# A change to a kernel

A Trainium2 kernel in Tile. Each change is traced through the code before it is run; then its result is given, and at the end why.

## The inputs

From the reference program:

~~~python
kernel_name = 'mk_gnn_ffn_d1_gnn_r8_42f988'
_drawn_inputs = setup_inputs
def setup_inputs(seed: int=0):
    np.random.seed(seed)
    _w = jnp.asarray
    def _rec_inputs():
        import jax
        import jax.numpy as jnp
        _gk = jax.random.key(seed)
        x = -0.0006008 + 1.001 * jax.random.normal(jax.random.fold_in(_gk, 1), (6250, 256), jnp.float32)
        src = jax.random.randint(jax.random.fold_in(_gk, 2), (100000,), 0, 6250, jnp.int32)
        dst = jax.random.randint(jax.random.fold_in(_gk, 3), (100000,), 0, 6250, jnp.int32)
        _o = jnp.argsort(dst, stable=True)
        src = src[_o]
        dst = dst[_o]
        return (x, src, dst)
    x, src, dst = _rec_inputs()
    def _L0_gnn_setup():
        import jax, jax.numpy as jnp
        import numpy as np
        N_NODES = 1250
        key = jax.random.key(seed)
        k1, k2, k3, k4 = jax.random.split(key, 4)
        h = jax.random.normal(k1, (N_NODES, 256), dtype=jnp.float32)
        edge_index = jax.random.randint(k2, (2, 40000), 0, N_NODES, dtype=jnp.int64)
        W = jax.random.normal(k3, (256, 512), dtype=jnp.float32) * (1.0 / np.sqrt(512.0))
        b = jax.random.normal(k4, (256,), dtype=jnp.float32) * 0.01
        return {'h': h, 'edge_index': edge_index, 'W': W, 'b': b}
    _L0_gnn_all = _L0_gnn_setup()
    _L0_gnn_in = {k: v for k, v in _L0_gnn_all.items() if k in ('W', 'b')}
    del _L0_gnn_all
    def _L0_ffn_setup():
        import jax, jax.numpy as jnp
        import numpy as np
        E = 8
        K = 2
        D = 256
        H = 512
        DOUT = 256
        EPS = 1e-05
        key = jax.random.key(seed)
        ks = jax.random.split(key, 9)
        s = 0.02
        return {'x': jax.random.normal(ks[0], (4, 1024, D), jnp.float32), 'gamma': 1.0 + 0.05 * jax.random.normal(ks[1], (D,), jnp.float32), 'beta': 0.05 * jax.random.normal(ks[2], (D,), jnp.float32), 'Wr': 0.01 * jax.random.normal(ks[3], (D, E), jnp.float32), 'br': jnp.zeros((E,), jnp.float32), 'W1': s * jax.random.normal(ks[4], (E, D, H), jnp.float32), 'b1': s * jax.random.normal(ks[5], (E, H), jnp.float32), 'W2': s * jax.random.normal(ks[6], (E, H, DOUT), jnp.float32), 'b2': s * jax.random.normal(ks[7], (E, DOUT), jnp.float32)}
    _L0_ffn_all = _L0_ffn_setup()
    _L0_ffn_in = {k: v for k, v in _L0_ffn_all.items() if k in ('gamma', 'beta', 'Wr', 'br', 'W1', 'b1', 'W2', 'b2')}
    del _L0_ffn_all
    return {'x': x, 'src': src, 'dst': dst, 'L0_gnn_W': _L0_gnn_in['W'], 'L0_gnn_b': _L0_gnn_in['b'], 'L0_ffn_gamma': _L0_ffn_in['gamma'], 'L0_ffn_beta': _L0_ffn_in['beta'], 'L0_ffn_Wr': _L0_ffn_in['Wr'], 'L0_ffn_br': _L0_ffn_in['br'], 'L0_ffn_W1': _L0_ffn_in['W1'], 'L0_ffn_b1': _L0_ffn_in['b1'], 'L0_ffn_W2': _L0_ffn_in['W2'], 'L0_ffn_b2': _L0_ffn_in['b2']}
def setup_inputs(seed=0):
    import zlib
    import numpy as np
    out = dict(_drawn_inputs(seed))
    spreads = {'L0_ffn_br': (0.0, 0.1)}
    factors = {'L0_gnn_b': 7.441,
     'L0_ffn_gamma': 7.443,
     'L0_ffn_beta': 6.444,
     'L0_ffn_b1': 8.0,
     'L0_ffn_b2': 5.237}
    for name, (base, spread) in spreads.items():
        noise = np.random.default_rng([zlib.crc32(name.encode()), seed]).standard_normal(out[name].shape)
        drawn = base * np.exp(spread * noise) if base else spread * noise
        out[name] = jnp.asarray(drawn.astype(out[name].dtype))
    for name, factor in factors.items():
        out[name] = (out[name] * factor).astype(out[name].dtype)
    return out
~~~

## The kernel

This version passes the check below. Parts that the changes do not touch are left out, as marked.

~~~python
from contextlib import ExitStack
import concourse.bass as bass
import concourse.tile as tile
from concourse import mybir
from concourse.masks import make_identity
from concourse._compat import with_exitstack
F32 = mybir.dt.float32
I32 = mybir.dt.int32
AF = mybir.ActivationFunctionType
ALU = mybir.AluOpType
AX = mybir.AxisListType
PSUM = bass.MemoryType.PSUM
DRAM = bass.MemoryType.DRAM
ET = mybir.EngineType
P = 128
EPS = 1e-5
C = 14
TB = 4
UB = 2
CW = 4
CAP = 64
BATCHES = (8, 8), (5, 5), (1, 2)
GB = 3
LATE = 40
XG = 28
RAW = 1
@with_exitstack
def gnn_ffn_kernel(ctx: ExitStack, tc: tile.TileContext, x, x_cols, src, dst, dst_next, gw, gw_t, gb, gb_cols, gamma, beta,
                   wr, br, w1, b1, w2, b2, out):
    nc = tc.nc
    N, D = x.shape
    NX, H = w1.shape[0], w1.shape[2]
    KD, KH = D // P, H // P
    NT = -(-N // P)
    TAIL = N - (NT - 1) * P
    EW = C * P
    W = src.shape[1]
    DZ = D + NX
    DA = DZ + 1
    HR = NT * P
    assert W == CW * sum(n for n, _ in BATCHES)
    SH = P
    HS = NX * SH + CAP
    XS = P + CAP
    SC = 2 * HS + XS * sum(n for _, n in BATCHES)
# ... lines 46 to 48 left out
    for n, tiles in BATCHES:
        B = Group()
        B.first, B.n, B.tiles = sum(b.n for b in batches), n, tiles
        B.at = HS + XS * sum(b.tiles for b in batches)
        B.row = batches[-1].end_row if batches else 0
        B.more_row = B.row + n * NX * SH
        B.end_row = B.more_row + XS * tiles
        B.left = n * NX * SH // (2 * P) + tiles
        batches.append(B)
    const = ctx.enter_context(tc.tile_pool(name="const", bufs=1))
    small = ctx.enter_context(tc.tile_pool(name="small", bufs=3))
    ps = ctx.enter_context(tc.tile_pool(name="ps", bufs=2, space=PSUM))
    dram = ctx.enter_context(tc.tile_pool(name="dram", bufs=1, space=DRAM))
    z_d = dram.tile([HR, DZ], F32, name="z_d")
    u_d = dram.tile([HR, DZ], F32, name="u_d")
    sums_d = [dram.tile([P, DA], F32, name=f"sums_d{i}") for i in range(2)]
    y_d = dram.tile([batches[-1].end_row, D], F32, name="y_d")
    AR = -(-(N + EW) // P)
    x1_d = dram.tile([N + P, D], F32, name="x1_d")
    PR = CAP * D // 4
    plan_d = dram.tile([-(-(N + P) // PR) * PR, 4], F32, name="plan_d")
    acc_d = dram.tile([AR * P, DA], F32, name="acc_d")
    ident = const.tile([P, P], F32, name="ident")
    make_identity(nc, ident)
    ones = const.tile([P, P], F32, name="ones")
    nc.vector.memset(ones, 1.0)
    before = const.tile([P, NX, NX], F32, name="before")
    cols = ps.tile([P, 2 * P], F32, name="cols", bufs=1)
    lane = const.tile([P, 1], F32, name="lane")
    col = cols[:, :P]
    upper = const.tile([P, P], F32, name="upper")
    fast_pools = ctx.enter_context(ExitStack())
    edges = fast_pools.enter_context(tc.tile_pool(name="edges", bufs=1))
    rstd_x = edges.tile([P, NT], F32, name="rstd_x")
    u_pools = fast_pools.enter_context(ExitStack())
    u_pool = u_pools.enter_context(tc.tile_pool(name="u", bufs=2))
    x_t = u_pool.tile([P, NT, KD, P], F32, name="x_t", bufs=1)
    gc = u_pool.tile([P, 2 * KD, DZ + NX], F32, name="gc", bufs=1)
    early_pools = ctx.enter_context(ExitStack())
    early = early_pools.enter_context(tc.tile_pool(name="early", bufs=2, side="right"))
    br_sb = const.tile([P, NX], F32, name="br_sb")
    gamma_sb = const.tile([P, KD], F32, name="gamma_sb")
    beta_sb = const.tile([P, KD], F32, name="beta_sb")
    wr_sb = const.tile([P, KD, NX], F32, name="wr_sb")
    gw_sb = early.tile([P, 2 * KD, DZ], F32, name="gw_sb", bufs=1)
    gw_rows = early.tile([P, KD, 2 * D], F32, name="gw_rows", bufs=1)
    gb_p = early.tile([P, KD], F32, name="gb_p", bufs=1)
# ... lines 96 to 103 left out
    nc.scalar.dma_start(beta_sb, beta)
    nc.scalar.dma_start(br_sb, bass.AP(tensor=br.tensor, offset=br.offset, ap=[[0, P], [1, NX]]))
    order = ctx.enter_context(ExitStack())
    order.enter_context(tc.manual_schedule(engines={ET.PE, ET.SP, ET.Pool, ET.DVE, ET.Activation}))
    ej = early.tile([P, NX, NX], I32, name="ej", bufs=1)
    nc.gpsimd.iota(ej, pattern=[[-1, NX], [1, NX]], base=0, channel_multiplier=0)
    coli = early.tile([P, 2 * P], I32, name="coli", bufs=1)
    nc.gpsimd.iota(coli, pattern=[[1, 2 * P]], base=0, channel_multiplier=0)
    lanei = early.tile([P, 1], I32, name="lanei", bufs=1)
    nc.gpsimd.iota(lanei, pattern=[[1, 1]], base=0, channel_multiplier=1)
    src_i = const.tile([P, W, C], I32, name="src_i")
    dst_i = const.tile([P, W, C], I32, name="dst_i")
    xg = [edges.tile([P, DA], F32, name=f"xg{i}") for i in range(XG)]
    def constants():
        for g in xg:
            nc.vector.memset(g[:, D:DZ], 0.0)
            nc.vector.memset(g[:, DZ:], 1.0)
        nc.vector.tensor_scalar(before, ej, 0.0, None, op0=ALU.is_lt)
        nc.scalar.activation(cols, coli, AF.Copy)
        nc.vector.tensor_copy(lane, lanei)
        nc.vector.tensor_scalar(upper, col, lane, None, op0=ALU.is_gt)
    def root(a, n, width):
        r = small.tile([P, width], F32, name="root")
        nc.scalar.activation(r[:, :n], a[:, :n], AF.Sqrt)
        return r
    def rsqrt(y, a, r, n, width):
        nc.vector.reciprocal(y[:, :n], r[:, :n])
        t = small.tile([P, width], F32, name="newton")
        nc.vector.tensor_mul(t[:, :n], y[:, :n], y[:, :n])
        nc.vector.tensor_mul(t[:, :n], t[:, :n], a[:, :n])
        nc.vector.tensor_scalar(t[:, :n], t[:, :n], -0.5, 1.5, op0=ALU.mult, op1=ALU.add)
        nc.vector.tensor_mul(y[:, :n], y[:, :n], t[:, :n])
    def statistics(mv, t):
        st = small.tile([P, 6], F32, name="st")
        nc.vector.bn_stats(st, t)
        nc.vector.bn_aggr(mv, st)
    def load_x(pool, name, t0, n, width, bufs):
        full = n - 1 if t0 + n == NT and TAIL < P else n
        xt = pool.tile([P, width, D], F32, name=name, bufs=bufs)
        if full < n:
            nc.vector.memset(xt[:, full, :], 0.0)
            nc.sync.dma_start(xt[:TAIL, full, :], x[(t0 + full) * P:N, :])
        step = 1 if t0 == 0 and width == TB else TB
        for i in range(0, full, step):
            m = min(step, full - i)
            nc.sync.dma_start(xt[:, i:i + m, :],
                              x[(t0 + i) * P:(t0 + i + m) * P, :].rearrange("(t p) d -> p t d", p=P))
        return xt
    def rows_of(d, t0, n):
        return d[t0 * P:(t0 + n) * P, :].rearrange("(t p) d -> p t d", p=P)
    rc = const.tile([P, KD, NX], F32, name="rc")
    router_b = const.tile([P, NX], F32, name="router_b")
    gb_r = const.tile([P, NX], F32, name="gb_r")
    def router_weights():
        wg = early.tile([P, KD, NX], F32, name="wg", bufs=1)
        for k in range(KD):
            nc.vector.tensor_scalar(wg[:, k, :], wr_sb[:, k, :], gamma_sb[:, k:k + 1], None, op0=ALU.mult)
        pr = ps.tile([P, NX], F32, name="py", bufs=1)
        for k in range(KD):
            nc.tensor.matmul(pr, ones, wg[:, k, :], start=(k == 0), stop=(k == KD - 1))
        for k in range(KD):
            nc.vector.scalar_tensor_tensor(rc[:, k, :], pr, -1.0 / D, wg[:, k, :], op0=ALU.mult, op1=ALU.add)
    def router_columns(h):
        pr = ps.tile([P, KD, NX], F32, name="py", bufs=1)
        for i in range(KD):
            for k in range(KD):
                nc.tensor.matmul(pr[:, i, :], gw_rows[:, k, h * D + i * P:h * D + (i + 1) * P], rc[:, k, :],
                                 start=(k == 0), stop=(k == KD - 1))
        nc.vector.tensor_copy(gw_sb[:, h * KD:(h + 1) * KD, D:], pr)
    def router_biases():
        wide = early.tile([P, 2, KD, P], F32, name="wide_b", bufs=1)
        nc.vector.tensor_copy(wide[:, 0], gb_p[:, :, None].to_broadcast([P, KD, P]))
        nc.vector.tensor_copy(wide[:, 1], beta_sb[:, :, None].to_broadcast([P, KD, P]))
        return wide
    def add_biases(wide):
        pr = ps.tile([P, 2, NX], F32, name="py", bufs=1)
        for j, w in ((0, rc), (1, wr_sb)):
            for k in range(KD):
                nc.tensor.matmul(pr[:, j, :], wide[:, j, k, :], w[:, k, :], start=(k == 0), stop=(k == KD - 1))
        nc.vector.tensor_copy(gb_r, pr[:, 0, :])
        nc.vector.tensor_tensor(router_b, pr[:, 1, :], br_sb, op=ALU.add)
    def center_weights(h):
        pc = ps.tile([P, DZ], F32, name="pm")
        for k in range(KD):
            nc.tensor.matmul(pc, ones, gw_sb[:, h * KD + k, :], start=(k == 0), stop=(k == KD - 1))
        for k in range(KD):
            nc.vector.scalar_tensor_tensor(gc[:, h * KD + k, :DZ], pc, -1.0 / D, gw_sb[:, h * KD + k, :],
                                           op0=ALU.mult, op1=ALU.add)
            if h == 0:
                nc.vector.tensor_copy(gc[:, k, DZ:], rc[:, k, :])
    def product(t, h):
        n = DZ if h else DZ + NX
        pz = ps.tile([P, n], F32, name=("ph", "pm")[t % 2])
        for k in range(KD):
            nc.tensor.matmul(pz, x_t[:, t, k, :], gc[:, h * KD + k, :n], start=(k == 0), stop=(k == KD - 1))
        return pz
    def z_statistics(A, some):
        if A.mv is None:
            A.mv = small.tile([P, 2 * TB, 2], F32, name="mv", bufs=2)
        for i in some:
            t = A.first + i
            statistics(A.mv[:, i, :], xts[t - t % TB][:, t % TB, :])
    def z_deviations(A):
        a = small.tile([P, 2 * TB], F32, name="var_eps")
        nc.vector.tensor_scalar(a[:, :A.n], A.mv[:, :A.n, 1], EPS, None, op0=ALU.add)
        rsqrt(rstd_x[:, A.first:A.first + A.n], a, root(a, A.n, 2 * TB), A.n, 2 * TB)
    def z_block(t0, between):
        n = min(TB, NT - t0)
        zt = early.tile([P, TB, DZ], F32, name="zt", bufs=3)
        for i in range(0, n, 2):
            m = min(2, n - i)
            for j in range(m):
                t = t0 + i + j
                nc.scalar.activation(zt[:, i + j, :], product(t, 1), AF.Identity, scale=rstd_x[:, t:t + 1])
            if i + m == n or t0 >= blocks[-3]:
                i0 = i if t0 >= blocks[-3] else 0
                nc.sync.dma_start(rows_of(z_d, t0 + i0, i + m - i0), zt[:, i0:i + m, :])
            for _ in ahead[:2 if t0 == TB else 1]:
                ahead.pop(0)()
            if between:
                for f in between.pop(0):
                    f()
    mv_e = edges.tile([P, RAW, C, 2], F32, name="mv_e")
    rstd_e = edges.tile([P, RAW, C], F32, name="rstd_e")
    def raw_statistics(some):
        for t in some:
            statistics(mv_e[:, t // C, t % C, :], xg[t][:, :D])
    def raw_deviations(g):
        a = small.tile([P, C], F32, name="var_eps_e", bufs=1)
        nc.vector.tensor_scalar(a, mv_e[:, g, :, 1], EPS, None, op0=ALU.add)
        rsqrt(rstd_e[:, g, :], a, root(a, C, C), C, C)
    def scale_raw(some):
        for t in some:
            nc.scalar.activation(xg[t][:, :D], xg[t][:, :D], AF.Identity, scale=rstd_e[:, t // C, t % C:t % C + 1])
    wrong = const.tile([P, 3], F32, name="wrong")
    def load_edges():
        nc.sync.dma_start(dst_i, dst)
    def gather_raw():
        nc.sync.dma_start(src_i, src)
        for t in range(RAW * C):
            nc.gpsimd.indirect_dma_start(
                out=xg[t][:, :D], out_offset=None, in_=x[:, :],
                in_offset=bass.IndirectOffsetOnAxis(ap=src_i[:, t // C, t % C:t % C + 1], axis=0))
    def load_follow():
        follow = u_pool.tile([P, W, C], I32, name="follow", bufs=1)
        nc.sync.dma_start(follow, dst_next)
        return follow
    def check_order(follow, i):
        some = slice(i * W // 2, (i + 1) * W // 2)
        down = u_pool.tile([P, W // 2, C], F32, name="down", bufs=1)
        nc.vector.tensor_tensor(down, dst_i[:, some], follow[:, some], op=ALU.is_gt)
        nc.vector.reduce_max(wrong[:, i:i + 1], down.rearrange("p g c -> p (g c)"), axis=AX.X)
    start_i = edges.tile([1, W], I32, name="start_i")
    span_i = edges.tile([1, W], I32, name="span_i")
    bases = edges.tile([P, 2, W + 1], F32, name="bases")
    token = edges.tile([P, W], F32, name="token")
    tail_i = edges.tile([P, 1], I32, name="tail_i")
    wrongs = const.tile([1, 1], F32, name="wrongs")
    def place_windows():
        rows = early.tile([1, 2, W + 1], F32, name="rows", bufs=1)
        nc.vector.tensor_copy(rows[:, 0, :W], dst_i[0:1, :, 0])
        nc.vector.memset(rows[:, 0, 0:1], 0.0)
        nc.vector.memset(rows[:, 0, W:], float(N))
        nc.vector.memset(rows[:, 1, W:], 0.0)
        nc.vector.tensor_tensor(rows[:, 1, :W], rows[:, 0, 1:], rows[:, 0, :W], op=ALU.subtract)
        furthest = early.tile([1, W], F32, name="furthest", bufs=1)
        nc.vector.tensor_scalar(furthest, cols[0:1, :W], float(P - 1), float(N - P), op0=ALU.mult, op1=ALU.min)
        nc.vector.memset(furthest[:, W - 1:], float(N))
        nc.vector.tensor_tensor(start_i, rows[:, 0, :W], furthest, op=ALU.min)
        nc.vector.tensor_scalar(span_i, rows[:, 1, :W], 0.0, float(P - 1), op0=ALU.max, op1=ALU.min)
        return rows
    def spread_windows(rows):
        pb = ps.tile([P, 2, W + 1], F32, name="py", bufs=1)
        nc.tensor.matmul(pb, ones[0:1, :], rows, start=True, stop=True)
        nc.vector.tensor_copy(bases, pb)
    def place_rows():
        nc.vector.tensor_scalar(token, bases[:, 1, :W], lane, None, op0=ALU.is_gt)
        tail_f = early.tile([P, 1], F32, name="tail_f", bufs=1)
        nc.vector.tensor_tensor(tail_f, bases[:, 0, W - 1:W], lane, op=ALU.add)
        nc.vector.tensor_scalar(tail_f, tail_f, float(N - 1), None, op0=ALU.min)
        nc.vector.tensor_copy(tail_i, tail_f)
    def check_windows():
        wide = early.tile([P, W], F32, name="wide", bufs=1)
        nc.vector.tensor_scalar(wide[:, :W - 1], bases[:, 1, :W - 1], float(P - 1), None, op0=ALU.is_gt)
        nc.vector.tensor_scalar(wide[:, W - 1:], bases[:, 1, W - 1:W], float(P), None, op0=ALU.is_gt)
        late = early.tile([P, W], F32, name="late", bufs=1)
        nc.vector.tensor_scalar(late, cols[:, :W], N / W, -float(LATE), op0=ALU.mult, op1=ALU.add)
        nc.vector.tensor_tensor(late, late, bases[:, 0, :W], op=ALU.is_gt)
        nc.vector.tensor_add(wide, wide, late)
        wide_any = early.tile([P, 1], F32, name="wide_any", bufs=1)
        nc.vector.reduce_sum(wide_any, wide, axis=AX.X)
        nc.vector.scalar_tensor_tensor(wrong[:, 2:3], bases[:, 0, W - 2:W - 1], float(N - P), wide_any,
                                       op0=ALU.is_gt, op1=ALU.add)
    def sum_wrongs():
        pw = ps.tile([1, 3], F32, name="py", bufs=1)
        nc.tensor.matmul(pw, ones[:, 0:1], wrong, start=True, stop=True)
        nc.vector.reduce_sum(wrongs, pw, axis=AX.X)
    def u_stages():
        def load(B):
            B.x = load_x(u_pool, "xu", B.first, B.n, UB, 4)
        def one(B):
            B.ut = u_pool.tile([P, UB, DZ], F32, name="u_t", bufs=3)
            nc.vector.tensor_tensor(B.ut[:, :B.n, :D], B.x[:, :B.n, :],
                                    gb_sb[:, None, :].to_broadcast([P, B.n, D]), op=ALU.add)
        def two(B):
            for i in range(B.n):
                t = B.first + i
                pu = product(t, 0)
                nc.vector.tensor_tensor(B.ut[:, i, D:], pu[:, DZ:], gb_r, op=ALU.add)
                nc.vector.scalar_tensor_tensor(B.ut[:, i, :], pu[:, :DZ], rstd_x[:, t:t + 1], B.ut[:, i, :],
                                               op0=ALU.mult, op1=ALU.add)
        def put(B):
            nc.sync.dma_start(rows_of(u_d, B.first, B.n), B.ut[:, :B.n, :])
        pairs = []
        for t0 in range(0, NT, UB):
            B = Group()
            B.first, B.n = t0, min(UB, NT - t0)
            pairs.append(B)
        for B in pairs[:3]:
            load(B)
        def step(t):
            if t + 3 < len(pairs):
                load(pairs[t + 3])
            if t < len(pairs):
                one(pairs[t])
                two(pairs[t])
            if t > 0:
                put(pairs[t - 1])
        return [lambda t=t: step(t) for t in range(len(pairs) + 1)]
    blocks = list(range(0, NT, TB))
    mvs, xts = {}, {}
    def load_block(t0):
        n = min(TB, NT - t0)
        xts[t0] = load_x(early, "xt", t0, n, TB, 6)
        nc.sync.dma_start(x_t[:, t0:t0 + n], x_cols[:, t0:t0 + n])
# ... lines 339 to 341 left out
    gb_sb = u_pool.tile([P, D], F32, name="gb_sb", bufs=1)
    nc.sync.dma_start(gb_sb, bass.AP(tensor=gb.tensor, offset=gb.offset, ap=[[0, P], [1, D]]))
    placed_rows = []
    def some(f, g, first, n):
        return lambda: f(range(g * C + first, g * C + min(first + n, C)))
    wide_b = []
    steps = [[constants], [lambda: placed_rows.append(place_windows())], [lambda: router_columns(0)],
             [lambda: spread_windows(placed_rows[0])], [lambda: wide_b.append(router_biases())],
             [lambda: center_weights(0)], [place_rows], [lambda: add_biases(wide_b[0])], [check_windows], [], [], [], [],
             [some(raw_statistics, 0, 0, 3)], [some(raw_statistics, 0, 3, 2)], [some(raw_statistics, 0, 5, 2)],
             [some(raw_statistics, 0, 7, 2)], [some(raw_statistics, 0, 9, 2)], [some(raw_statistics, 0, 11, 3)]]
# ... lines 353 to 356 left out
    while t0 < NT:
        A = Group()
        A.first, A.n, A.mv = t0, min(TB if t0 < 2 * TB else 2 * TB, NT - t0), None
        pieces = [lambda A=A, i=i: z_statistics(A, range(i, min(i + 2, A.n))) for i in range(0, A.n, 2)]
        last = pieces.pop()
        pieces.append(lambda A=A, last=last: (last(), z_deviations(A)))
# ... lines 363 to 376 left out
    raw_deviations(0)
    scale_raw(range(C))
    u_tasks = u_stages()
    follow = load_follow()
    zero = u_pool.tile([CAP, D], F32, name="zero", bufs=1)
    nc.vector.memset(zero, 0.0)
    early_pools.close()
    b1_sb = const.tile([P, NX, KH], F32, name="b1_sb")
    b2_sb = const.tile([P, NX, D], F32, name="b2_sb")
    def all_rows(row, dims):
        return bass.AP(tensor=row.tensor, offset=row.offset, ap=[[0, P], *dims])
    loads = [(b1_sb, b1), (b2_sb, all_rows(b2, [[D, NX], [1, D]]))]
    loads += [(y_d[at + P:at + XS, :], zero) for B in batches for at in range(B.more_row, B.end_row, XS)]
    loads += [(plan_d[at:at + PR, :].rearrange("(p a) c -> p (a c)", p=CAP), zero)
              for at in range(0, plan_d.shape[0], PR)]
    def weights(pool):
        w1_sb = pool.tile([P, NX, KD, H], F32, name="w1_sb", bufs=1)
        w2_sb = pool.tile([P, NX, KH, D], F32, name="w2_sb", bufs=1)
        first = [(w1_sb[:, e], w1[e].rearrange("(k p) h -> p k h", p=P)) for e in range(NX)]
        second = [(w2_sb[:, e], w2[e].rearrange("(k p) d -> p k d", p=P)) for e in range(NX)]
        parts = first[:2]
        for e in range(0, NX, 2):
            parts += first[e + 2:e + 4] + second[e:e + 2]
        return w1_sb, w2_sb, parts
    def variances(G):
        n = G.n
        G.a = small.tile([P, CW], F32, name="var_eps4")
        nc.vector.tensor_scalar(G.a[:, :n], G.mv[:, :n, 1], 1.0 + EPS, EPS * EPS, op0=ALU.mult, op1=ALU.add)
    def norms(G, work):
        n = G.n
        y = G.scale = small.tile([P, CW], F32, name="rstd")
        rsqrt(y, G.a, G.root, n, CW)
        G.xn = []
        for i in range(n):
            xn = work.tile([P, D], F32, name="xn", bufs=min(n, CW))
            nc.vector.tensor_scalar(xn, G.x1[i][:, :D], G.mv[:, i, 0:1], y[:, i:i + 1],
                                    op0=ALU.subtract, op1=ALU.mult)
            G.xn.append(xn)
    def roots(G):
        G.root = root(G.a, G.n, CW)
    def logits(G):
        n = G.n
        lg = G.lg = small.tile([P, CW, NX], F32, name="lg", bufs=2)
        for i in range(n):
            nc.vector.scalar_tensor_tensor(lg[:, i, :], G.x1[i][:, D:], G.scale[:, i:i + 1], router_b,
                                           op0=ALU.mult, op1=ALU.add)
    def route(G, work):
        n, lg = G.n, G.lg
        top = small.tile([P, CW], F32, name="top")
        nc.vector.reduce_max(top[:, :n], lg[:, :n], axis=AX.X)
        less = small.tile([P, CW, NX], F32, name="less", bufs=2)
# ... lines 428 to 432 left out
        ahead = small.tile([P, CW, NX, NX], F32, name="ahead", bufs=1)
# ... lines 434 to 436 left out
        above = small.tile([P, CW, NX, NX], F32, name="above", bufs=1)
        nc.vector.tensor_tensor(above[:, :n], other, own, op=ALU.is_gt)
        nc.vector.tensor_add(above[:, :n], above[:, :n], ahead[:, :n])
        G.rank = work.tile([P, CW, NX], F32, name="rank", bufs=2)
        nc.vector.reduce_sum(G.rank[:, :n], above[:, :n], axis=AX.X)
    def exps(G):
        G.ex = small.tile([P, CW, NX], F32, name="ex", bufs=2)
        nc.scalar.activation(G.ex[:, :G.n], G.less[:, :G.n], AF.Exp)
    def weigh(G, work):
        n = G.n
        nc.vector.scalar_tensor_tensor(G.ex[:, :n], G.rank[:, :n], 2.0, G.ex[:, :n],
                                       op0=ALU.is_lt, op1=ALU.mult)
        total = small.tile([P, CW], F32, name="wsum")
        nc.vector.reduce_sum(total[:, :n], G.ex[:, :n], axis=AX.X)
        nc.vector.reciprocal(total[:, :n], total[:, :n])
        G.w = work.tile([P, CW, NX], F32, name="w", bufs=GB)
        nc.vector.tensor_tensor(G.w[:, :n], G.ex[:, :n], total[:, :n, None].to_broadcast([P, n, NX]),
                                op=ALU.mult)
    work = fast_pools.enter_context(tc.tile_pool(name="work", bufs=2, side="right"))
    HC = C // 2
    xs = work.tile([P, CW * KD * 2 * P + CAP], F32, name="xs", bufs=1)
    nc.vector.memset(xs[:, CW * KD * 2 * P:], 0.0)
    def window_rows(g):
        r = nc.values_load(start_i[0:1, g:g + 1], engines=(ET.SP,), min_val=0, max_val=N - P if g < W - 1 else N,
                           skip_runtime_bounds_check_because="clamped to it")
        return bass.ds(r, P)
    def gather(g, c):
        nc.gpsimd.indirect_dma_start(
            out=xg[(g * C + c) % XG][:, :DZ], out_offset=None, in_=z_d[:, :],
            in_offset=bass.IndirectOffsetOnAxis(ap=src_i[:, g, c:c + 1], axis=0))
    def hot_tiles(V, c):
        if c == 0:
            V.rel = small.tile([P, C], F32, name="rel")
            nc.vector.tensor_scalar(V.rel, dst_i[:, V.g, :], bases[:, 0, V.g:V.g + 1], None, op0=ALU.subtract)
        hot = work.tile([P, HC, P], F32, name="hot")
        V.hot.append(hot)
        nc.vector.tensor_tensor(hot, col[:, None, :].to_broadcast([P, HC, P]),
                                V.rel[:, c:c + HC, None].to_broadcast([P, HC, P]), op=ALU.is_equal)
    def add_edges(V, c):
        if c == 0:
            V.pS = ps.tile([P, DA], F32, name="pS")
        nc.tensor.matmul(V.pS, V.hot[c // HC][:, c % HC, :], xg[(V.g * C + c) % XG],
                         start=(c == 0), stop=(c == C - 1))
    def take_raw_sums(V):
        V.raw = work.tile([P, D], F32, name="raw", bufs=1)
        nc.scalar.activation(V.raw, V.pS[:, :D], AF.Copy)
    def turn_raw_sums(V):
        pt = ps.tile([P, KD, P], F32, name="pm")
        for k in range(KD):
            nc.tensor.transpose(pt[:, k, :], V.raw[:, k * P:(k + 1) * P], ident)
        V.raw_t = work.tile([P, KD, P], F32, name="raw_t", bufs=1)
        nc.scalar.activation(V.raw_t, pt, AF.Copy)
    def multiply_raw_sums(V):
        for k in range(KD):
            nc.tensor.matmul(V.pS[:, :DZ], V.raw_t[:, k, :], gc[:, KD + k, :DZ], start=(k == 0), stop=(k == KD - 1))
    def shared_row(V):
        if V.g > 0:
            nc.vector.tensor_tensor(V.pS[0:1, :], V.pS[0:1, :], V.before.row, op=ALU.add)
    def keep_sums(V):
        V.sums = work.tile([P, DA], F32, name="sums", bufs=1)
        nc.scalar.activation(V.sums, V.pS, AF.Copy)
    def put_sums(V):
        if V.g < W - 1:
            nc.sync.dma_start(sums_d[V.g % 2], V.sums)
    def share_row(V):
        if V.g < W - 1:
            r = nc.values_load(span_i[0:1, V.g:V.g + 1], engines=(ET.SP,), min_val=0, max_val=P - 1,
                               skip_runtime_bounds_check_because="clamped to it")
            V.row = work.tile([1, DA], F32, name="row", bufs=1)
            nc.sync.dma_start(V.row, sums_d[V.g % 2][bass.ds(r, 1), :])
    def load_u(V):
        if V.g < W - 1:
            V.x1 = work.tile([P, DZ], F32, name="x1", bufs=CW)
            nc.sync.dma_start(V.x1, u_d[window_rows(V.g), :])
        else:
            V.x1 = u_last
    u_last = edges.tile([P, DZ], F32, name="u_last")
    def load_last():
        nc.gpsimd.indirect_dma_start(
            out=u_last, out_offset=None, in_=u_d[:, :],
            in_offset=bass.IndirectOffsetOnAxis(ap=tail_i, axis=0))
    def window_x1(V):
        rdeg = small.tile([P, 1], F32, name="rdeg")
        nc.vector.tensor_scalar(rdeg, V.pS[:, DZ:], 1.0, None, op0=ALU.max)
        nc.vector.reciprocal(rdeg, rdeg)
        nc.vector.scalar_tensor_tensor(V.x1, V.pS[:, :DZ], rdeg, V.x1, op0=ALU.mult, op1=ALU.add)
        nc.sync.dma_start(x1_d[window_rows(V.g), :], V.x1[:, :D])
    def choices(G):
        n = G.n
        both = G.both = small.tile([P, 2, CW, NX], F32, name="both", bufs=2)
        nc.vector.scalar_tensor_tensor(both[:, 0], G.rank, 2.0,
                                       token[:, G.first:G.first + n, None].to_broadcast([P, n, NX]),
                                       op0=ALU.is_lt, op1=ALU.mult)
        less = small.tile([P, CW, NX, NX], F32, name="ahead", bufs=1)
        nc.vector.tensor_tensor(less, both[:, 0, :, None, :].to_broadcast([P, n, NX, NX]),
                                before[:, None, :, :].to_broadcast([P, n, NX, NX]), op=ALU.mult)
        nc.vector.reduce_sum(both[:, 1], less, axis=AX.X)
    def count_tokens(G, K):
        n, both = G.n, G.both
        pc = ps.tile([P, 3, CW, NX], F32, name="pm")
# ... lines 537 to 539 left out
        place = work.tile([P, CW, NX], F32, name="place", bufs=GB)
        nc.vector.scalar_tensor_tensor(place, pc[:, 2], 1.0, both[:, 0], op0=ALU.add, op1=ALU.mult)
        G.place = place
        q = small.tile([P, CW, NX], F32, name="q", bufs=2)
        nc.vector.tensor_tensor(q, both[:, 0], pc[:, 1], op=ALU.mult)
        nc.vector.tensor_add(q, q, place)
        q2 = G.to = small.tile([P, 2, CW], F32, name="q2", bufs=2)
        for r in range(2):
            mine = small.tile([P, CW, NX], F32, name="mine", bufs=2)
# ... lines 549 to 551 left out
    def one_hot_slots(G, i):
        to = work.tile([P, 2 * P], F32, name="to", bufs=3)
        nc.vector.tensor_scalar(to, cols, G.to[:, 0, i:i + 1], None, op0=ALU.is_equal)
        nc.vector.scalar_tensor_tensor(to, cols, G.to[:, 1, i:i + 1], to, op0=ALU.is_equal, op1=ALU.add)
        G.one_hot[i] = to
    def sort_tokens(G, i):
        px = ps.tile([P, KD, 2 * P], F32, name="pm")
        for k in range(KD):
            nc.tensor.matmul(px[:, k, :], G.xn[i][:, k * P:(k + 1) * P], G.one_hot[i], start=True, stop=True)
        for k in range(KD):
            at = (i * KD + k) * 2 * P
            nc.scalar.activation(xs[:, at:at + 2 * P], px[:, k, :], AF.Identity,
                                 bias=beta_sb[:, k:k + 1], scale=gamma_sb[:, k:k + 1])
    for i, B in enumerate(batches):
        B.end = edges.tile([1, NX], F32, name=f"end{i}")
        B.limit = edges.tile([1, NX], F32, name=f"limit{i}")
        B.of = edges.tile([1, B.tiles], F32, name=f"of{i}")
        B.used = edges.tile([1, 1], F32, name=f"used{i}")
        for state in (B.end, B.limit, B.of, B.used):
            nc.vector.memset(state, 0.0)
    def share_runs(K):
        K.count_e = K.count[:, 0].rearrange("o j e -> o e j")
        runs = K.runs_f = small.tile([1, NX, CW, 2], F32, name="runs", bufs=2)
        part = small.tile([1, NX, CW, CW], F32, name="above", bufs=1)
# ... lines 576 to 578 left out
        over = K.over = small.tile([1, NX, CW], F32, name="over", bufs=1)
        nc.vector.tensor_add(over, runs[:, :, :, 0], K.count_e)
        nc.vector.tensor_scalar(over, over, float(SH), None, op0=ALU.is_gt)
        within = small.tile([1, NX, CW], F32, name="within", bufs=1)
        nc.vector.scalar_tensor_tensor(within, over, 0.0, K.count_e, op0=ALU.is_equal, op1=ALU.mult)
        K.kept = small.tile([1, NX], F32, name="kept", bufs=1)
        nc.vector.reduce_sum(K.kept, within, axis=AX.X)
    def place_rest(K):
        B = K.batch
        rest = K.rest = small.tile([1, NX], F32, name="rest", bufs=1)
        nc.vector.reduce_sum(rest, K.count_e, axis=AX.X)
        nc.vector.tensor_tensor(rest, rest, K.kept, op=ALU.subtract)
        need = K.need = small.tile([1, NX], F32, name="need", bufs=1)
        nc.vector.tensor_add(need, B.end, rest)
        nc.vector.tensor_tensor(need, need, B.limit, op=ALU.is_gt)
        lower8 = small.tile([1, NX, NX], F32, name="lower8", bufs=1)
        nc.vector.tensor_tensor(lower8, before[0:1], need[:, None, :].to_broadcast([1, NX, NX]), op=ALU.mult)
        tile_of = K.tile_of = small.tile([1, NX], F32, name="tile_of", bufs=1)
# ... lines 597 to 599 left out
        at = small.tile([1, NX], F32, name="tile_at", bufs=1)
        nc.vector.tensor_scalar(at, tile_of, float(XS), None, op0=ALU.mult)
        K.rest_at = small.tile([1, NX], F32, name="rest_at", bufs=1)
        for state, ahead, to in ((B.end, 0.0, K.rest_at), (B.limit, float(P), B.limit)):
            step = small.tile([1, NX], F32, name="step", bufs=1)
# ... lines 605 to 608 left out
    def place_runs(K):
        B, runs = K.batch, K.runs_f
        shift = small.tile([1, NX], F32, name="shift", bufs=1)
        nc.vector.scalar_tensor_tensor(shift, K.rest_at, float(B.at - K.at), K.kept, op0=ALU.add, op1=ALU.subtract)
        nc.vector.scalar_tensor_tensor(shift, cols[0:1, :NX], -float(SH), shift, op0=ALU.mult, op1=ALU.add)
        at = small.tile([1, NX, CW], F32, name="within", bufs=1)
# ... lines 615 to 618 left out
        K.row_f = work.tile([1, NX, CW], F32, name="row_f")
# ... lines 620 to 623 left out
        K.runs = work.tile([1, NX, CW, 2], I32, name="runs_i")
        nc.vector.tensor_copy(K.runs, runs)
    def tile_experts(K):
        B = K.batch
        mine = small.tile([1, NX], F32, name="mine_e", bufs=1)
        nc.vector.tensor_tensor(mine, K.need, cols[0:1, :NX], op=ALU.mult)
        cmp = small.tile([1, B.tiles, NX], F32, name="cmp", bufs=1)
# ... lines 631 to 633 left out
        of = small.tile([1, B.tiles], F32, name="of", bufs=1)
        nc.vector.reduce_sum(of, cmp, axis=AX.X)
        nc.vector.tensor_add(B.of, B.of, of)
        high = small.tile([1, 3], F32, name="high", bufs=1)
# ... lines 638 to 643 left out
        if K.index == B.first + B.n - 1:
            B.expert = work.tile([1, B.tiles], I32, name="expert_i", bufs=len(batches))
            nc.vector.tensor_scalar(B.expert, B.of, float(NX - 1), None, op0=ALU.min)
    def find_rows(K):
        G = K.group
        pr = ps.tile([P, NX, CW], F32, name="pm")
        nc.tensor.matmul(pr, ones[0:1, :], K.row_f, start=True, stop=True)
        plan = G.plan = work.tile([P, CW, 4], I32, name="plan")
        weights_of = plan.bitcast(F32)
        row = small.tile([P, CW, NX], F32, name="q", bufs=2)
        nc.vector.scalar_tensor_tensor(row, G.place, float(K.row - 1), pr.rearrange("p e j -> p j e"),
                                       op0=ALU.add, op1=ALU.add)
        nc.vector.scalar_tensor_tensor(row, G.place, 0.0, row, op0=ALU.is_gt, op1=ALU.mult)
        rows_f = small.tile([P, 2, CW], F32, name="rows_f", bufs=2)
        for r in range(2):
            for what, to in ((row, rows_f[:, r]), (G.w, weights_of[:, :, 2 + r])):
                mine = small.tile([P, CW, NX], F32, name="mine", bufs=2)
# ... lines 661 to 664 left out
    def put_plan(G, j):
        nc.sync.dma_start(plan_d[window_rows(G.first + j), :], G.plan.bitcast(F32)[:, j, :])
    plans = edges.tile([P, NT, 4], I32, name="plans")
    planned = 0
    def load_plans(K):
        nonlocal planned
        first = planned
        while planned < NT and min(W - 1, int((min(N, (planned + 1) * P) - 1 + LATE) * W / N)) < K.first + CW:
            planned += 1
        K.nodes = range(first, planned)
        full = min(planned, N // P)
        for a, b, n in ((first, full, P), (full, planned, TAIL)):
            if a < b:
                nc.sync.dma_start(plans.bitcast(F32)[:n, a:b, :],
                                  plan_d[a * P:(b - 1) * P + n, :].rearrange("(t p) c -> p t c", p=n))
# ... lines 680 to 695 left out
    def clear_slots(part):
        size = SC // 4
        nc.vector.memset(xe[:, :, part * size:SC if part == 3 else (part + 1) * size], 0.0)
    def in_turn(items, of):
        return [(us, f, of) for t in range(len(items) + 2) for d in range(3)
                if 0 <= t - d < len(items) and d < len(items[t - d]) for us, f in items[t - d][d]]
    def expert_stages(K):
        B = K.batch
        def hidden(U, h):
            if h == 0:
                U.hid = slots.tile([P, KH, 2 * P], F32, name="hid")
            ph = ps.tile([P, KH // 2, 2 * P], F32, name="ph")
# ... lines 708 to 719 left out
        def result(U, h):
            if h == 0:
                U.py = ps.tile([P, 2, D], F32, name="py", bufs=1)
# ... lines 723 to 725 left out
            if h == 1:
                ys = slots.tile([P, 2, D], F32, name="rows", bufs=3)
# ... lines 728 to 733 left out
        for e in range(0, NX, 2):
            U = Group()
# ... lines 736 to 740 left out
    def more_stages(B):
        def one(T):
# ... lines 743 to 748 left out
            ph = ps.tile([P, H], F32, name="ph")
# ... lines 750 to 753 left out
            T.pre = slots.tile([P, H], F32, name="rows", bufs=3)
            nc.vector.tensor_copy(T.pre, ph)
        def two(T):
            pt = ps.tile([P, KH, P], F32, name="ph")
            for c in range(KH):
                nc.tensor.transpose(pt[:, c, :], T.pre[:, c * P:(c + 1) * P], ident)
            T.hid = slots.tile([P, KH, 2 * P], F32, name="hid")
            for c in range(KH):
                nc.scalar.activation(T.hid[:, c, :P], pt[:, c, :], AF.Gelu,
                                     bias=b1_sb[:, bass.ds(T.e, 1), c:c + 1].rearrange("p a c -> p (a c)"))
        def three(T):
            py = ps.tile([P, 2, D], F32, name="py", bufs=1)
            for c in range(KH):
                nc.tensor.matmul(py[:, 0, :], T.hid[:, c, :P],
                                 w2_sb[:, bass.ds(T.e, 1), c, :].rearrange("p a d -> p (a d)"),
                                 start=(c == 0), stop=(c == KH - 1))
            ys = slots.tile([P, 2, D], F32, name="rows", bufs=3)
            nc.vector.tensor_tensor(ys[:, 0, :], py[:, 0, :],
                                    b2_sb[:, bass.ds(T.e, 1), :].rearrange("p a d -> p (a d)"), op=ALU.add)
            at = B.more_row + T.first * XS
            nc.sync.dma_start(y_d[at:at + P, :], ys[:, 0, :])
            B.left -= 1
        items = []
        for i in range(B.tiles):
            T = Group()
            T.first = i
            items.append([[(1.7, lambda T=T: one(T))], [(0.5, lambda T=T: two(T))], [(1.75, lambda T=T: three(T))]])
        return in_turn(items, B)
    def spare():
        nonlocal spares
        spares += 1
        return xg[(W * C + spares - 1) % XG][:, :D]
    def gather_rows(K, n, V):
        V.rows = slice(n * P, min((n + 1) * P, N))
        count = V.rows.stop - V.rows.start
        V.o = spare()[:count]
        nc.sync.dma_start(V.o, x1_d[V.rows, :])
        V.y2 = [spare()[:count] for _ in range(2)]
        for r in range(2):
            nc.gpsimd.indirect_dma_start(
                out=V.y2[r], out_offset=None, in_=y_d[:K.batch.end_row, :],
                in_offset=bass.IndirectOffsetOnAxis(ap=plans[:count, n, r:r + 1], axis=0))
    def add_rows(n, V):
        count = V.rows.stop - V.rows.start
        for r in range(2):
            nc.vector.scalar_tensor_tensor(V.o, V.y2[r], plans.bitcast(F32)[:count, n, 2 + r:3 + r], V.o,
                                           op0=ALU.mult, op1=ALU.add)
        nc.sync.dma_start(out[V.rows, :], V.o)
    tasks, later, Ks, sums, adds = [], {}, [], [], []
    slots, w1_sb, w2_sb, xe = None, None, None, None
    now, spent, clock, due, added, spares = None, 0.0, 0.0, 0.0, 0.0, 0
    class Steps:
        x1, var, roots, norms, route, exps, weigh, choices, count = 2, 5, 7, 9, 11, 14, 15, 16, 19
        hot, sort = (22, 24, 26, 28), (26, 28, 30, 32)
        runs, rest, place, tiles, copied, rows, pace, start, apart = 30, 33, 36, 39, 40, 46, 1.5, 60, 2
    class LastSteps:
        x1, var, roots, norms, route, exps, weigh, choices, count = 2, 4, 5, 6, 7, 8, 9, 10, 12
        hot, sort = (13, 14, 17, 18), (15, 16, 19, 20)
        runs, rest, place, tiles, copied, rows, pace, start, apart = 15, 16, 19, 24, 21, 22, 1, 29, 1
    def at(t, f, *args):
        later.setdefault(max(t, now), []).append(lambda: f(*args))
    def window_done(V, G, K, t):
        i = V.g - K.first
        S = LastSteps if K.first + CW == W else Steps
        G.x1.append(V.x1)
        more = 0
        if V.g < RAW:
            take_raw_sums(V)
            at(t + 1, turn_raw_sums, V)
            at(t + 3, multiply_raw_sums, V)
            more = 4
        at(t + more, shared_row, V)
        at(t + 1 + more, keep_sums, V)
        at(t + 4 + more // 2, put_sums, V)
        at(t + 8 + more // 4, share_row, V)
        at(t + S.x1 + more, window_x1, V)
        at(t + S.x1 + more, statistics, G.mv[:, i, :], V.x1[:, :D])
        if i < CW - 1:
            return
        at(t + S.var, variances, G)
        at(t + S.roots, roots, G)
        at(t + S.norms, norms, G, work)
        at(t + S.norms, logits, G)
        at(t + S.route, route, G, work)
        at(t + S.exps, exps, G)
        at(t + S.weigh, weigh, G, work)
# ... lines 840 to 856 left out
    def start_experts(K):
        B = K.batch
        tasks.extend(expert_stages(K))
        if K.index == B.first + B.n - 1:
            tasks.extend(more_stages(B))
        Ks.append(K)
        sums.extend((K, n) for n in K.nodes)
    def sum_rows():
# ... lines 865 to 871 left out
        while sums and not sums[0][0].batch.left and clock >= due and left < XG:
# ... lines 873 to 875 left out
            V = Group()
# ... lines 877 to 897 left out
    def new_window(g, V_before):
        V = Group()
        V.g, V.before, V.hot = g, V_before, []
        hot_tiles(V, 0)
        return V
    now = 0
    V = new_window(0, None)
# ... lines 905 to 910 left out
    for index in range(W // CW):
        K = Group()
        K.index, K.first = index, index * CW
        K.batch = next(B for B in batches if index < B.first + B.n)
        K.row = K.batch.row + (index - K.batch.first) * NX * SH
        K.at = 0 if index % 2 == 0 else SC - HS
        K.last = max(K.at + HS, K.batch.at + XS * K.batch.tiles) - CAP
        K.count = work.tile([1, 2, CW, NX], F32, name="count")
        G = K.group = Group()
        G.n, G.first, G.x1 = CW, K.first, []
        G.mv = small.tile([P, CW, 2], F32, name="mv4", bufs=2)
        for g in range(K.first, K.first + CW):
            if g > 0:
                V = V_next
            for c in range(C):
# ... lines 926 to 936 left out
                if u_tasks and t % 2 == 0:
                    u_tasks.pop(0)()
                    if not u_tasks:
                        u_pools.close()
                        slots = fast_pools.enter_context(tc.tile_pool(name="slots", bufs=2))
                        at(t + 60, load_last)
                        xe = slots.tile([P, KD, SC], F32, name="xe", bufs=1)
# ... lines 944 to 958 left out
    wrong_i = const.tile([1, 1], I32, name="wrong_i")
# ... lines 960 to 963 left out
    with tc.If(wrong_r > 0), tc.tile_pool(name="gp", bufs=1) as gp:
        w1_sb, w2_sb, parts = weights(gp)
        for to, what in parts:
            nc.sync.dma_start(to, what)
        zeros = gp.tile([P, DA], F32, name="zeros")
# ... lines 969 to 971 left out
        lower = gp.tile([P, P], F32, name="lower")
        nc.vector.tensor_scalar(lower, col, lane, None, op0=ALU.is_lt)
        with tc.For_i(0, W * C) as j:
            idx = gp.tile([P, 2], I32, name="idx")
            for k, i in enumerate((src_i, dst_i)):
                nc.vector.tensor_copy(idx[:, k:k + 1], i.rearrange("p a b -> p (a b)")[:, bass.ds(j, 1)])
            ze = gp.tile([P, DA], F32, name="ze")
# ... lines 979 to 982 left out
            own = gp.tile([P, 1], F32, name="own")
            nc.vector.tensor_copy(own, idx[:, 1:2])
            pr = ps.tile([P, P], F32, name="pm")
            nc.tensor.transpose(pr, own.to_broadcast([P, P]), ident)
            same = gp.tile([P, P], F32, name="same")
            nc.vector.tensor_scalar(same, pr, own, None, op0=ALU.is_equal)
            earlier = gp.tile([P, P], F32, name="earlier")
            nc.vector.tensor_mul(earlier, same, lower)
            count = gp.tile([P, 1], F32, name="count")
            nc.vector.reduce_sum(count, earlier, axis=AX.X)
            spare = gp.tile([P, 1], F32, name="spare")
            nc.vector.scalar_tensor_tensor(spare, lane, float(N), own, op0=ALU.add, op1=ALU.subtract)
            nc.vector.scalar_tensor_tensor(spare, count, 0.0, spare, op0=ALU.is_gt, op1=ALU.mult)
            to = gp.tile([P, 1], I32, name="to")
            nc.vector.tensor_add(to, spare, own)
            pm = ps.tile([P, DA], F32, name="pS")
            nc.tensor.matmul(pm, same, ze, start=True, stop=True)
            merged = gp.tile([P, DA], F32, name="merged")
# ... lines 1001 to 1004 left out
        def node_tile(rows):
            G = Group()
            G.n = 1
            sums = gp.tile([P, DA], F32, name="sums")
            uw = gp.tile([P, DZ], F32, name="uw")
            nc.sync.dma_start(sums, acc_d[rows, :])
            nc.sync.dma_start(uw, u_d[rows, :])
            rdeg = gp.tile([P, 1], F32, name="rdeg")
            nc.vector.tensor_scalar(rdeg, sums[:, DZ:], 1.0, None, op0=ALU.max)
            nc.vector.reciprocal(rdeg, rdeg)
            acc = gp.tile([P, DZ], F32, name="acc")
            nc.vector.scalar_tensor_tensor(acc, sums[:, :DZ], rdeg, uw, op0=ALU.mult, op1=ALU.add)
            G.x1 = [acc]
            G.mv = gp.tile([P, 1, 2], F32, name="mv1")
# ... lines 1019 to 1023 left out
            xn_t = gp.tile([P, KD, P], F32, name="xn_t")
            for k in range(KD):
                pt = ps.tile([P, P], F32, name="pm")
# ... lines 1027 to 1032 left out
            for e in range(NX):
                hid = gp.tile([P, KH, P], F32, name="hid")
                for c in range(KH):
                    ph = ps.tile([P, P], F32, name="ph")
# ... lines 1037 to 1040 left out
                py = ps.tile([P, D], F32, name="py", bufs=1)
                for c in range(KH):
                    nc.tensor.matmul(py, hid[:, c, :], w2_sb[:, e, c, :], start=(c == 0), stop=(c == KH - 1))
                y = gp.tile([P, D], F32, name="y")
# ... lines 1045 to 1051 left out
def kernel(**inputs):
# ... lines 1053 to 1055 left out
    def columns(x):
        rows = np.concatenate([x, np.zeros((-len(x) % P, x.shape[1]), x.dtype)])
        return rows.reshape(-1, P, x.shape[1] // P, P).transpose(3, 0, 2, 1)
    def lanes(edges):
        return edges.reshape(-1, C, P).transpose(2, 0, 1)
    a = {k: np.asarray(v) for k, v in inputs.items()}
# ... lines 1062 to 1086 left out
    args = [nc.dram_tensor(k, v.shape, mybir.dt.from_np(v.dtype), kind="ExternalInput").ap()
            for k, v in arrays.items()]
    out = nc.dram_tensor("out_dram", a["x"].shape, F32, kind="ExternalOutput").ap()
# ... lines 1090 to 1094 left out
~~~

## The check

Each version is built for the chip and then run in the instruction-level simulator with its race detector on. The run must end, and the outputs must be finite and agree with the reference within bounds. A version can fail by a data race, a semaphore race, a deadlock, NaN or inf, wrong values, a read of memory that it has not written, or a refusal by the build. The simulator fills memory that was never written with NaN and refuses most reads of bytes that still belong to an earlier tile. Tile gives a tile its slot at its first write; tiles of one tag take their slots in the order in which the code first writes them, while other ready work may be reordered; a deadlock over slots is found when the kernel is built.

## Change 1, to the kernel above

~~~diff
--- before.py
+++ after.py
@@ -5,6 +5,7 @@
 from concourse.masks import make_identity
 from concourse._compat import with_exitstack
 F32 = mybir.dt.float32
+F32R = mybir.dt.float32r
 I32 = mybir.dt.int32
 AF = mybir.ActivationFunctionType
 ALU = mybir.AluOpType
@@ -22,8 +23,8 @@
 BATCHES = (8, 8), (5, 5), (1, 2)
 GB = 3
 LATE = 40
-XG = 28
-RAW = 1
+XG = 14
+RAW = 0
 @with_exitstack
 def gnn_ffn_kernel(ctx: ExitStack, tc: tile.TileContext, x, x_cols, src, dst, dst_next, gw, gw_t, gb, gb_cols, gamma, beta,
                    wr, br, w1, b1, w2, b2, out):
@@ -113,11 +114,9 @@
     nc.gpsimd.iota(lanei, pattern=[[1, 1]], base=0, channel_multiplier=1)
     src_i = const.tile([P, W, C], I32, name="src_i")
     dst_i = const.tile([P, W, C], I32, name="dst_i")
-    xg = [edges.tile([P, DA], F32, name=f"xg{i}") for i in range(XG)]
+    xgs = [edges.tile([P, DZ], F32, name=f"xgs{i}") for i in range(XG)]
+    xg = [edges.tile([P, DZ], F32R, name=f"xg{i}") for i in range(XG)]
     def constants():
-        for g in xg:
-            nc.vector.memset(g[:, D:DZ], 0.0)
-            nc.vector.memset(g[:, DZ:], 1.0)
         nc.vector.tensor_scalar(before, ej, 0.0, None, op0=ALU.is_lt)
         nc.scalar.activation(cols, coli, AF.Copy)
         nc.vector.tensor_copy(lane, lanei)
@@ -348,8 +347,8 @@
     steps = [[constants], [lambda: placed_rows.append(place_windows())], [lambda: router_columns(0)],
              [lambda: spread_windows(placed_rows[0])], [lambda: wide_b.append(router_biases())],
              [lambda: center_weights(0)], [place_rows], [lambda: add_biases(wide_b[0])], [check_windows], [], [], [], [],
-             [some(raw_statistics, 0, 0, 3)], [some(raw_statistics, 0, 3, 2)], [some(raw_statistics, 0, 5, 2)],
-             [some(raw_statistics, 0, 7, 2)], [some(raw_statistics, 0, 9, 2)], [some(raw_statistics, 0, 11, 3)]]
+             [], [], [],
+             [], [], []]
     router_weights()
     router_columns(1)
     center_weights(1)
@@ -374,8 +373,6 @@
         z_block(t0, steps if t0 >= blocks[3] else None)
     assert not ahead
     assert not steps
-    raw_deviations(0)
-    scale_raw(range(C))
     u_tasks = u_stages()
     follow = load_follow()
     zero = u_pool.tile([CAP, D], F32, name="zero", bufs=1)
@@ -468,14 +465,14 @@
         if c == 0:
             V.rel = small.tile([P, C], F32, name="rel")
             nc.vector.tensor_scalar(V.rel, dst_i[:, V.g, :], bases[:, 0, V.g:V.g + 1], None, op0=ALU.subtract)
-        hot = work.tile([P, HC, P], F32, name="hot")
+        hot = work.tile([P, HC, P], F32R, name="hot")
         V.hot.append(hot)
         nc.vector.tensor_tensor(hot, col[:, None, :].to_broadcast([P, HC, P]),
                                 V.rel[:, c:c + HC, None].to_broadcast([P, HC, P]), op=ALU.is_equal)
     def add_edges(V, c):
         if c == 0:
             V.pS = ps.tile([P, DA], F32, name="pS")
-        nc.tensor.matmul(V.pS, V.hot[c // HC][:, c % HC, :], xg[(V.g * C + c) % XG],
+        nc.tensor.matmul(V.pS[:, :DZ], V.hot[c // HC][:, c % HC, :], xg[(V.g * C + c) % XG],
                          start=(c == 0), stop=(c == C - 1))
     def take_raw_sums(V):
         V.raw = work.tile([P, D], F32, name="raw", bufs=1)
@@ -782,7 +779,7 @@
     def spare():
         nonlocal spares
         spares += 1
-        return xg[(W * C + spares - 1) % XG][:, :D]
+        return xgs[(W * C + spares - 1) % XG][:, :D]
     def gather_rows(K, n, V):
         V.rows = slice(n * P, min((n + 1) * P, N))
         count = V.rows.stop - V.rows.start
~~~

### Trace

1. The hunks, in order.
 - A new name `F32R`.
 - `XG` goes from 28 to 14 and `RAW` from 1 to 0. These touch the `xg` ring index, `mv_e`, `rstd_e`, `gather_raw` and the branch in `window_done`.
 - `xg` becomes 14 float32r tiles of width `DZ`, and `xgs` is 14 new F32 tiles of width `DZ`. The two memsets in `constants` (columns `D:DZ` to 0, column `DZ:` to 1) go.
 - The six `raw_statistics` entries in `steps` become empty lists.
 - `raw_deviations(0)` and `scale_raw(range(C))` go.
 - `hot` becomes float32r.
 - `add_edges` writes `V.pS[:, :DZ]` instead of all of `V.pS`.
 - `spare` returns from `xgs`.

2. Widths. D = 256 and NX = 8, so DZ = 264 and DA = 265. The z rows carry 264 columns. Column 264 of the old `xg` held 1.0, and a one-hot matmul over it summed to the number of edges per node, which is the degree. `pS` is still `[P, DA]`, 1060 bytes, inside one 2 KiB bank.

3. Space. The old ring was 28 x 1060 = 29680 bytes per partition. The new pair is 28 x 1056 = 29568 bytes. `hot` keeps its 4-byte elements. Nothing grows.

4. `RAW = 0` and the tiles sized by it: `mv_e = edges.tile([P, RAW, C, 2], ...)` is now `[128, 0, 14, 2]`, and `rstd_e` is `[128, 0, 14]`. Does anything write or read them? Their users are `raw_statistics`, `raw_deviations` and `scale_raw`, and the printed calls to all three are removed. Neither tile has a printed first write, so neither asks for a slot. Whether the `tile()` call accepts a zero extent is not shown by any printed line. It stays a small risk of a refusal.

5. `steps` and its count: six lists are replaced by six empty lists, so the length stays 9 + 4 + 6 = 19 and each pop still happens. `assert not steps` sees the same count. This closes.

6. Gathers. `gather` writes `out=xg[(g * C + c) % XG][:, :DZ]` with `in_=z_d[:, :]`. The source is F32 and the destination float32r. By the Trainium skill's page on DMA, a float32r destination always counts as a cast, and a cast needs a DMA issued from GpSimd. This one is `nc.gpsimd.indirect_dma_start`, so the issuing engine is the right one. With XG = 14, edge tile (0, 0) uses slot 0, (0, 13) slot 13, (1, 0) slot 0 again, and (27, 13) slot 391 % 14 = 13.

7. Are all bytes of `xg` written before the matmul reads them? The matmul reads the whole tile, 264 columns, and the gather writes `[:, :DZ]`, which is all of it. For window 0 the raw gathers vanish, because `range(RAW * C)` is empty. The gathers that prime the ring lie around lines 905 to 910 and 926 to 936, which are left out, so their range is not judged. Slot reuse goes through tile accesses, where Tile orders a gather behind the earlier matmul's read. No race is seen.

8. The matmul operands: `V.hot[...]` is float32r `[128, 128]` and `xg[...]` is float32r `[128, 264]`, so both sides share one dtype. The output has 264 fp32 columns, under the 512 of a bank. `hot` is written directly by `nc.vector.tensor_tensor(... is_equal)` from F32 inputs, holding only 0 and 1. No illegal operand appears here.

9. `spare` indexes `xgs` modulo 14. `V.o` is filled from `x1_d` by SP with F32 on both sides, so no cast is needed on that queue, and `V.y2` by an indirect DMA before `add_rows` reads it. `[:, :D]` fits in 264. `sum_rows` is partly left out, so its use of `left < XG` is not judged. The printed writes precede the printed reads.

10. Now column 264 of `pS`. Who writes it? The old matmul had N = 265 and output `V.pS`. The new one writes `V.pS[:, :DZ]`, columns 0 to 263. Other writers of `pS` in the fast path:
 - `multiply_raw_sums` writes `V.pS[:, :DZ]` and only runs for `V.g < RAW`, now never.
 - `shared_row` writes `V.pS[0:1, :]` only for `V.g > 0`, on partition 0, and it reads the same column first.
 The remaining tile of that tag, `pm = ps.tile([P, DA], F32, name="pS")`, belongs to the block under `tc.If(wrong_r > 0)` after all windows. Nothing printed in the fast path initialises the column.

11. Could the bank hold leftover data? Tag `pS` has two slots and each takes a bank of its own: `cols` 1, `py` 1, `pm` 2, `ph` 2, `pS` 2, which makes 8. No other tag writes in those two banks. At g = 0 the slot is fresh, so column 264 has never been written on any of the 128 partitions.

12. Who reads it? For g = 0, with t the end of the window and `more = 0`:
 - `at(t + more, shared_row, V)` does nothing, since g is not above 0.
 - `at(t + 1 + more, keep_sums, V)` runs `nc.scalar.activation(V.sums, V.pS, AF.Copy)`, which reads all 265 columns on 128 partitions, column 264 among them.
 - `at(t + S.x1 + more, window_x1, V)` with S.x1 = 2 reads `V.pS[:, DZ:]` alone, for `rdeg`.
 The left-out rest of `window_done` comes after these calls. The diff adds no writer in any left-out line.

13. A middle window, g = 10: `shared_row` adds `V.before.row`, 265 wide and fetched from `sums_d`, which already carries the unwritten column. The tensor input `V.pS[0:1, :]` also includes column 264. For g = 27 the same holds with `LastSteps`. So every window repeats the fault and no branch avoids it.

14. Even if the read were tolerated, `rdeg` would not be the degree, and `x1 = pS * rdeg + u` would be wrong for every node. The simulator fills such bytes with NaN, so the NaN would come from the unwritten column itself and not from arithmetic. The Trainium skill does not say that PSUM gets any initial value within a kernel that could stand in for the count.

15. Weighing. The zero-extent tiles and hidden priming lines are possible faults only. The unwritten degree column is certain on every schedule, since it depends on no order, and it is first met at window 0's `keep_sums`. The forecast is that the run stops on a read of PSUM bytes that nothing wrote; reporting it as NaN is the nearest alternative.

Verdict before the run: it reads memory that it has not written, or goes out of bounds (chance of passing: 3 in 100).

### Result

The version read memory that it had not written, or went out of bounds.

~~~text
RuntimeError: Attempt to read data for psum tensor pS_836 (id: 58) accessed memory that's partially uninitialized
~~~

## Trying a fix

Steps 10 and 12 found this fault: `pS_836` in the message is a tile of tag `pS`, written only through `V.pS[:, :DZ]`, so "partially uninitialized" fits column 264. A repair can again sum a column of ones per edge; widening `xg` does so within the same float32r matmul.

~~~diff
--- before.py
+++ after.py
@@ -116,6 +116,8 @@
     dst_i = const.tile([P, W, C], I32, name="dst_i")
     xgs = [edges.tile([P, DZ], F32, name=f"xgs{i}") for i in range(XG)]
-    xg = [edges.tile([P, DZ], F32R, name=f"xg{i}") for i in range(XG)]
+    xg = [edges.tile([P, DA + 1], F32R, name=f"xg{i}") for i in range(XG)]
     def constants():
+        for g in xg:
+            nc.vector.tensor_copy(g[:, DZ:], ones[:, :2])
         nc.vector.tensor_scalar(before, ej, 0.0, None, op0=ALU.is_lt)
         nc.scalar.activation(cols, coli, AF.Copy)
@@ -472,6 +474,7 @@
     def add_edges(V, c):
         if c == 0:
-            V.pS = ps.tile([P, DA], F32, name="pS")
-        nc.tensor.matmul(V.pS[:, :DZ], V.hot[c // HC][:, c % HC, :], xg[(V.g * C + c) % XG],
+            V.edge_sums = ps.tile([P, DA + 1], F32, name="pS")
+            V.pS = V.edge_sums[:, :DA]
+        nc.tensor.matmul(V.edge_sums, V.hot[c // HC][:, c % HC, :], xg[(V.g * C + c) % XG],
                          start=(c == 0), stop=(c == C - 1))
     def take_raw_sums(V):
~~~

Each matmul now writes all 266 columns, and column 264 sums ones into the degree. The width stays even, as 264 was; 1064 bytes fit a bank, and 14 x (1056 + 1064) = 29680 bytes equals the old ring. The gathers write only `:DZ`, so the ones remain. The risks are float32r rounding, which may turn a close expert choice, and left-out lines that may not suit a ring of 14. Together they leave about an even chance. Chance of passing: 56 in 100.

The patched version passed the check.

The run confirms that the widened matmul supplies the degree and that the float32r sums stay within the bounds; it was not run on a chip. The patch cures the fault and adds no ordering. It gives up the change's `DZ`-wide `xg`, keeping float32r, `XG = 14` and `RAW = 0`. No other printed place needs mending.

## Why change 1 failed

The rule comes from the stated check: a PSUM read may not touch bytes that nothing wrote. Before the change, `nc.vector.memset(g[:, DZ:], 1.0)` and a matmul into all of `V.pS` protected the readers of column 264.

A chip would be harmed (not run). By the Trainium skill's PSUM page, data persists from earlier kernels, so `rdeg` would come from leftover bytes rather than the edge count, and the sums would be scaled wrongly.

The trace in hindsight. The forecast was right. Step 10 decided it by listing the writers of column 264, and step 12 found the first reader in window 0. Step 13 is false in one detail: `W` is 4 x (8 + 5 + 1) = 56, so window 27 runs under `Steps`, and `LastSteps` serves only windows 52 to 55. The forecast does not rest on it. The first result settles the doubt of step 4: the build accepted `mv_e` and `rstd_e` with a zero extent, since the simulator ran. The patched version passed with the left-out priming of the gathers (step 7) and `left < XG` (step 9) in place, so neither hid a second fault that the check found.

To carry over. When a matmul's output or its operand tiles are narrowed, list every reader of the full accumulator, and find who now produces what the dropped column carried, here the edge count from a column of ones.
